# A change to a kernel

A Trainium2 kernel in Tile. Each change is traced through the code before it is run; then its result is given, and at the end why.

## The inputs

From the reference program:

~~~python
kernel_name = 'mk_xattn_ffn_d2_seqx_r4_1d46a8'
~~~

The reference program's inputs, by name, type and shape:

~~~text
x: float32 [2, 1024, 256]
ctx_1024: float32 [2, 77, 256]
fside_1x1xSxS2_0: float32 [1, 1, 1024, 77]
mask_BxSxS2_if1: int32 [2, 1024, 77]
L0_xattn_Wq: float32 [256, 256]
L0_xattn_Wk: float32 [256, 256]
L0_xattn_Wv: float32 [256, 256]
L0_xattn_Wo: float32 [256, 256]
L0_ffn_router_w: float32 [32, 256]
L0_ffn_router_bias: float32 [32]
L0_ffn_gate_w: float32 [32, 128, 256]
L0_ffn_up_w: float32 [32, 128, 256]
L0_ffn_down_w: float32 [32, 256, 128]
L0_ffn_sgate_w: float32 [512, 256]
L0_ffn_sup_w: float32 [512, 256]
L0_ffn_sdown_w: float32 [256, 512]
L1_xattn_Wq: float32 [256, 256]
L1_xattn_bq: float32 [256]
L1_xattn_Wk: float32 [256, 256]
L1_xattn_bk: float32 [256]
L1_xattn_Wv: float32 [256, 256]
L1_xattn_bv: float32 [256]
L1_xattn_Wo: float32 [256, 256]
L1_xattn_bo: float32 [256]
L1_ffn_gate_w: float32 [8, 256]
L1_ffn_gate_b: float32 [8]
L1_ffn_expert_bias: float32 [8]
L1_ffn_w1: float32 [8, 256, 1024]
L1_ffn_b1: float32 [8, 1024]
L1_ffn_w2: float32 [8, 1024, 256]
L1_ffn_b2: float32 [8, 256]
~~~

## The kernel

This version passes the check below. Parts that the changes do not touch are left out, as marked.

~~~python
from contextlib import ExitStack
import concourse.bass as bass
import concourse.bass_isa as bass_isa
import concourse.tile as tile
from concourse import mybir
from concourse.masks import make_identity
from concourse._compat import with_exitstack
F32 = mybir.dt.float32
I32 = mybir.dt.int32
BF16 = mybir.dt.bfloat16
F16 = mybir.dt.float16
AF = mybir.ActivationFunctionType
ALU = mybir.AluOpType
AX = mybir.AxisListType
PSUM = bass.MemoryType.PSUM
P = 128
D = 256
KC = D // P
B = 2
S = 1024
N = B * S
NT = N // P
TPB = S // P
NB = N // 512
H = 16
DH = D // H
HG = 8
NG = H // HG
SK = 77
RW = HG * SK
NV = (RW + P - 1) // P
# ... lines 32 to 35 left out
NP = H // 2
KR = 3 * 2 * DH
VW = DH + 1
VSEG = [(0, 3, 0), (1, 3, 3 * VW), (3, 3, 6 * VW), (4, 3, 9 * VW), (6, 2, 12 * VW)]
VC = 14 * VW
RUNS = [(0, 4), (4, 4), (8, 4), (12, 4)]
NSD = 1
BT = 2
EPS = 1e-5
@with_exitstack
def tile_xattn_ffn(ctx: ExitStack, tc: tile.TileContext, t_in, out):
    nc = tc.nc
    const = ctx.enter_context(tc.tile_pool(name="const", bufs=1))
    small = ctx.enter_context(tc.tile_pool(name="small", bufs=4))
    dram = ctx.enter_context(tc.tile_pool(name="dram", bufs=1, space=bass.MemoryType.DRAM))
    hd = dram.tile([N, D + E0], F32, tag="hd", name="hd")
    hx = dram.tile([N, 2 * D], F32, tag="hx", name="hx")
    yd = dram.tile([NS0 * P, D], F32, tag="yd", name="yd")
    x = const.tile([P, NT, D], F32, tag="x", name="x")
    ctxT = const.tile([P, KC, B, SK], F32, tag="ctx", name="ctx")
    def load_x(t0, t1):
        nc.sync.dma_start(x[:, t0:t1, :], t_in["x"][:, t0:t1, :])
    ident = const.tile([P, P], F32, tag="ident", name="ident")
    make_identity(nc, ident)
    ident_b = const.tile([P, P], BF16, tag="ident_b", name="ident_b")
    nc.vector.tensor_copy(ident_b, ident)
    vmask = const.tile([P, NV, HG], F32, tag="vmask", name="vmask")
# ... lines 63 to 71 left out
    def counter(shape, pattern, base, mult, dt, nm):
        ii = small.tile(shape, I32, tag="cnt_" + nm, name=nm + "i", bufs=1)
        nc.gpsimd.iota(ii, pattern=pattern, base=base, channel_multiplier=mult)
        f = const.tile(shape, dt, tag=nm, name=nm)
        nc.vector.tensor_copy(f, ii)
        return f
# ... lines 78 to 82 left out
    tokx = const.tile([P, NT, TOPK], F16, tag="tokx", name="tokx")
    nc.vector.tensor_copy(tokx, tok1[:, :, None].to_broadcast([P, NT, TOPK]))
    iota_e = const.tile([P, P, 16], F16, tag="iota_e", name="iota_e")
    nc.gpsimd.tensor_copy(iota_e, iota_f[:, :, None].to_broadcast([P, P, 16]))
    ones_b = const.tile([P, 512], BF16, tag="ones_b", name="ones_b")
    nc.gpsimd.memset(ones_b, 1.0)
    ustr = const.tile([P, P], BF16, tag="ustr", name="ustr")
# ... lines 90 to 93 left out
    uu = const.tile([P, 2, E0], BF16, tag="uu", name="uu")
# ... lines 95 to 100 left out
    hp = small.tile([P, 1], I32, tag="hp", name="hp", bufs=1)
    nc.gpsimd.iota(hp, pattern=[[0, 1]], base=0, channel_multiplier=1)
    nc.vector.tensor_scalar(hp, hp, 4, 1, ALU.arith_shift_right, ALU.bitwise_and)
    pmask = const.tile([P, 2], F32, tag="pmask", name="pmask")
    nc.vector.tensor_copy(pmask[:, 1:2], hp)
    nc.vector.tensor_scalar(pmask[:, 0:1], pmask[:, 1:2], -1.0, 1.0, ALU.mult, ALU.add)
    nhalf = const.tile([P, 8], F32, tag="nhalf", name="nhalf")
    nc.gpsimd.memset(nhalf, -0.5)
    selk = const.tile([P, 4, 2, KR], F16, tag="selk", name="selk")
# ... lines 110 to 114 left out
    selv = const.tile([SK, NV, P], F16, tag="selv", name="selv")
# ... lines 116 to 121 left out
    vm = const.tile([P, B * NG, VC // VW], F32, tag="vm", name="vm")
# ... lines 123 to 127 left out
    def load(shape, src, nm):
        d = const.tile(shape, F32, tag=nm, name=nm)
        nc.sync.dma_start(d, src)
        return d
    def ln_begin(t0, nt):
        d = dict(t0=t0, nt=nt)
        for nm, sh in (("st", [P, nt, 6]), ("mv", [P, nt, 2]), ("v", [P, nt]), ("r0", [P, nt]), ("q", [P, nt])):
            d[nm] = small.tile(sh, F32, tag=f"ln{nm}{nt}", name="ln" + nm)
        return d
    def ln_stats(d, i):
        nc.vector.bn_stats(d["st"][:, i, :], x[:, d["t0"] + i, :])
    def ln_aggr(d):
        for i in range(d["nt"]):
            nc.vector.bn_aggr(d["mv"][:, i, :], d["st"][:, i, :])
    def ln_var(d):
        nc.vector.tensor_scalar(d["v"], d["mv"][:, :, 1], EPS, None, ALU.add)
    def ln_root(d):
        nc.gpsimd.tensor_tensor(d["r0"], d["v"], nhalf[:, : d["nt"]], ALU.pow)
    def ln_newton(d, i):
        r0, q = d["r0"], d["q"]
        if i == 0:
            nc.vector.tensor_tensor(q, r0, r0, ALU.mult)
        elif i == 1:
            nc.vector.tensor_tensor(q, q, d["v"], ALU.mult)
        elif i == 2:
            nc.vector.tensor_scalar(q, q, -0.5, 1.5, ALU.mult, ALU.add)
        else:
            nc.vector.tensor_tensor(q, r0, q, ALU.mult)
    def ln_shift(d):
        nc.vector.scalar_tensor_tensor(d["r0"], d["mv"][:, :, 0], -1.0, d["q"], ALU.mult, ALU.mult)
    def ln_apply(d, i, dst):
        nc.scalar.activation(
            dst, x[:, d["t0"] + i, :], AF.Identity,
            bias=d["r0"][:, i : i + 1], scale=d["q"][:, i : i + 1],
        )
    def rows_of(dst, t0, nt):
        return dst[t0 * P : (t0 + nt) * P, :].rearrange("(i p) d -> p i d", p=P)
    def pow2(bound, pool, nm, least):
        n = bound.shape[1]
        b = pool.tile([P, n], F32, tag=nm + "b", name=nm + "b")
        nc.vector.tensor_scalar(b, bound, least, None, ALU.max)
        e = pool.tile([P, n], I32, tag=nm + "e", name=nm + "e")
        nc.vector.tensor_scalar(e, b.bitcast(I32), 0x7F800000, None, ALU.bitwise_and)
        s = pool.tile([P, 2, n], F32, tag=nm + "s", name=nm + "s")
        nc.vector.tensor_scalar(
            s[:, 0, :].bitcast(I32), e, -1.0, float((127 + 127 + 14) << 23), ALU.mult, ALU.add
        )
        nc.vector.tensor_scalar(s[:, 1, :].bitcast(I32), e, -float(14 << 23), None, ALU.add)
        return s[:, 0, :], s[:, 1, :]
    def greatest(src, rows, pool, nm, n=1):
        m = pool.tile([P, 2, n], F32, tag=nm + "m", name=nm + "m")
        if rows < P:
            nc.vector.memset(m[:, 0, :], 0.0)
        nc.vector.tensor_reduce(
            m[:rows, 0, :], src, AX.XY if len(src.shape) == 3 and n == 1 else AX.X, ALU.max,
            apply_absolute_value=True,
        )
        nc.gpsimd.partition_all_reduce(m[:, 1, :], m[:, 0, :], P, bass_isa.ReduceOp.absmax)
        return m[:, 1, :]
    def three_rows(vec, pool, nm):
        v = pool.tile([3, D], F32, tag="tr_v", name=nm + "v")
        nc.sync.dma_start(v, vec.partition_broadcast(3))
        parts = []
        for i in range(3):
            p = pool.tile([3, D], BF16, tag=f"tr_p{i}", name=f"{nm}p{i}")
# ... lines 193 to 196 left out
        r = const.tile([P, D], BF16, tag=nm, name=nm)
# ... lines 198 to 203 left out
    def attn_prep(l, ap, wk, ps, tag, w, maski=None):
        o = {"wq": w[:, 0], "wo": w[:, 3]}
        pk = ps.tile([P, NG, B * SK], F32, tag=tag, name="pk")
# ... lines 207 to 215 left out
        else:
            kT = wk.tile([P, NG, B * SK], F32, tag="kT", name="kT", bufs=1)
# ... lines 218 to 222 left out
        qs = ap.tile([P, 1], F32, tag="qbs", name="qbs")
        if l == 1:
            bb = greatest(bq, P, ap, "bb")
            nc.vector.scalar_tensor_tensor(qs, qb, 256.0, bb, ALU.mult, ALU.add)
        else:
            nc.vector.tensor_scalar(qs, qb, 256.0, None, ALU.mult)
        o["sq"], iq = pow2(qs, ap, "sq", 2.0 ** -15)
        sk, ik = pow2(kb, ap, "sk", 2.0 ** -15)
        k16 = wk.tile([P, 2, NG, B * SK], F16, tag="k16", name="k16", bufs=1)
        nc.scalar.activation(k16[:, 0], kT, AF.Copy, scale=sk)
        nc.vector.scalar_tensor_tensor(k16[:, 1], kT, sk, k16[:, 0], ALU.mult, ALU.subtract)
        beta = ap.tile([P, 1], F32, tag="beta", name="beta")
# ... lines 235 to 237 left out
        KS = ap.tile([KR, NP, 2, B * SK], F16, tag="KS", name=f"KS{l}")
        o["KS"] = KS
        for j0 in range(0, NP, 3):
            n = min(3, NP - j0)
            pr = ps.tile([KR, 3, B * SK], F32, tag=tag, name="pr")
# ... lines 243 to 254 left out
        pv = ps.tile([SK, B, D], F32, tag=tag, name="pv")
# ... lines 256 to 262 left out
        else:
            v = wk.tile([SK, B, D], F32, tag="v", name="v", bufs=1)
# ... lines 265 to 268 left out
        v16 = wk.tile([SK, 2, B * D], F16, tag="v16", name="v16", bufs=1)
# ... lines 270 to 274 left out
        VB = ap.tile([P, 2, B * NG, VC], F16, tag="VB", name=f"VB{l}")
# ... lines 276 to 281 left out
        for hl in range(2):
            for b in range(B):
                pr = ps.tile([P, NG, nseg, DH], F32, tag=tag, name="pr")
# ... lines 285 to 296 left out
        if l == 1:
            o["mask"] = ap.tile([P, NT, SK], BF16, tag="negm", name="negm")
            nc.vector.tensor_scalar(o["mask"], maski, 0.0, -(2.0 ** 100), ALU.is_equal, ALU.mult)
            yield o
    def attention(l, op, sli, pools, hook, add_y=None):
        work, ps_mm, ps_sc, ps_o, ps_r = pools
        if True:
            qd = dram.tile([2, D, N], F16, tag=f"qd{l}", name=f"qd{l}")
            BW = BT * P
            blocks = [dict() for _ in range(NT // BT)]
            def q_gather(m, j):
                for i in range(2):
                    t, k = BT * m + (2 * j + i) % BT, (2 * j + i) // BT
                    nc.gpsimd.indirect_dma_start(
                        x[:, t, :], None, yd,
                        bass.IndirectOffsetOnAxis(ap=sli[:, t, k : k + 1], axis=0),
                        compute_op=ALU.add,
                    )
            def q_stats(i):
                def go(m):
                    if i == 0:
                        blocks[m]["ln"] = ln_begin(BT * m, BT)
                    if l == 1:
                        add_y(BT * m + i)
                    ln_stats(blocks[m]["ln"], i)
                return go
            def q_aggr(m):
                ln_aggr(blocks[m]["ln"])
            def q_var(m):
                ln_var(blocks[m]["ln"])
            def q_root(m):
                ln_root(blocks[m]["ln"])
            def q_newton(i):
                return lambda m: ln_newton(blocks[m]["ln"], i)
            def q_shift(m):
                ln_shift(blocks[m]["ln"])
            def q_apply(i):
                def go(m):
                    d = blocks[m]["ln"]
                    if i == 0:
                        d["h"] = work.tile([P, BT, D], F32, tag="lnh", name="lnh", bufs=2)
                    ln_apply(d, i, d["h"][:, i, :])
                return go
            def q_turn(m):
                hT = work.tile([P, BT, KC, P], F32, tag="hT", name="hT", bufs=2)
                pt = ps_mm.tile([P, BT, KC, P], F32, tag="mm", name="pt")
                h = blocks[m]["ln"]["h"]
                for i in range(BT):
                    for kc in range(KC):
                        nc.tensor.transpose(pt[:, i, kc, :], h[:, i, kc * P : (kc + 1) * P], ident)
                nc.scalar.copy(hT, pt)
                blocks[m]["hT"] = hT
            def q_proj(g):
                def go(m):
                    if g == 0:
                        blocks[m]["pq"] = ps_mm.tile([P, NG, BW], F32, tag="mm", name="pq")
                    pq = blocks[m]["pq"]
                    for kc in range(KC):
                        nc.tensor.matmul(
                            pq[:, g, :].rearrange("p (i c) -> p i c", i=BT),
                            op["wq"][:, kc, g * P : (g + 1) * P],
                            blocks[m]["hT"][:, :, kc, :],
                            start=(kc == 0), stop=(kc == KC - 1 and l == 0),
                        )
                    if l == 1:
# ... lines 362 to 366 left out
            def q_hi(m):
                q16 = work.tile([P, 2, NG, BW], F16, tag="q16", name="q16", bufs=2)
                nc.scalar.activation(q16[:, 0], blocks[m]["pq"], AF.Copy, scale=op["sq"])
                blocks[m]["q16"] = q16
            def q_lo(m):
                q16 = blocks[m]["q16"]
                nc.vector.scalar_tensor_tensor(
                    q16[:, 1], blocks[m]["pq"], op["sq"], q16[:, 0], ALU.mult, ALU.subtract
                )
            def q_lay(m):
                c = slice(m * BW, (m + 1) * BW)
                for hl in range(2):
                    nc.sync.dma_start(
                        qd[hl, :, c].rearrange("(g p) c -> p g c", p=P), blocks[m]["q16"][:, hl]
                    )
            def q_take(m):
                c = slice(m * BW, (m + 1) * BW)
                q = work.tile([KR, NP, BW], F16, tag="QS", name="QS", bufs=2)
                for i, hl in enumerate((0, 0, 1)):
                    nc.sync.dma_start(
                        q[32 * i : 32 * i + 32], qd[hl, :, c].rearrange("(j r) c -> r j c", r=32)
                    )
                blocks[m] = dict(QS=q)
# ... lines 390 to 392 left out
            def scores(u):
                t, g = units[u]
                KS = op["KS"]
                sc = ps_sc.tile([P, HG, P], F32, tag="sc", name="sc")
                q = blocks[t // BT]["QS"]
                c = slice((t % BT) * P, (t % BT + 1) * P)
                for i in range(2):
                    for j in range(2):
                        pr = 4 * g + 2 * i + j
                        nc.tensor.matmul(
                            sc[:, 2 * (2 * i + j) : 2 * (2 * i + j) + 2, :SK], q[:, pr, c],
                            KS[:, pr].rearrange("p i (b k) -> p i b k", b=B)[:, :, t // TPB, :],
                            start=(j == 0), stop=(j == 1 and l == 0),
                        )
                    if l == 1:
# ... lines 408 to 413 left out
            def bias_or_max(u):
                t, g = units[u]
                sck = st[u]["sc"][:, :, :SK]
                a = work.tile([P, HG, SK], F32, tag="a", name="a", bufs=5)
                mx = small.tile([P, HG], F32, tag="mx", name="mx")
                st[u].update(a=a, mx=mx)
                if l == 0:
# ... lines 421 to 423 left out
                    )
                else:
                    nc.vector.tensor_reduce(mx, sck, AX.X, ALU.max)
            def shift(u):
                sc, a, mx = st[u].pop("sc"), st[u]["a"], st[u].pop("mx")
                mxb = mx[:, :, None].to_broadcast([P, HG, SK])
                if l == 0:
                    nc.vector.tensor_reduce(mx, a, AX.X, ALU.max)
                    nc.gpsimd.tensor_tensor(a, a, mxb, ALU.subtract)
                else:
                    nc.vector.tensor_tensor(a, sc[:, :, :SK], mxb, ALU.subtract)
            def exps(u):
                a = st[u]["a"]
                nc.scalar.activation(a, a, AF.Exp, scale=1.0 if l == 0 else op["beta"])
            def weights(u):
                p16 = work.tile([P, 2, NV * P], F16, tag="p16", name="p16")
                nc.vector.memset(p16[:, :, RW:], 0.0)
                st[u]["p16"] = p16
            def high(u):
                nc.scalar.copy(st[u]["p16"][:, 0, :RW], st[u]["a"].rearrange("p h k -> p (h k)"))
            def turn(u):
                a, p16 = st[u].pop("a"), st[u].pop("p16")
                eng = nc.gpsimd
                eng.tensor_tensor(
                    p16[:, 1, :RW], a.rearrange("p h k -> p (h k)"), p16[:, 0, :RW], ALU.subtract
                )
                pT = work.tile([P, 2 * NV, P], F16, tag="pT", name="pT", bufs=5)
                nc.sync.dma_start_transpose(pT, p16.rearrange("p a c -> p (a c)"))
                st[u]["pT"] = pT
            def values(u):
                t, g = units[u]
                q = (t // TPB) * NG + g
                VB = op["VB"]
                pT = st[u].pop("pT")
                po = ps_o.tile([P, HG, VW], F32, tag="po", name="po")
                pf = po.rearrange("p h d -> p (h d)")
                order = [(j, 0, 0) for j in (0, 2, 4, 1, 3)]
                order += [(j, a, b) for j in range(NV) for a, b in ((0, 1), (1, 0))]
                for n, (j, a, b) in enumerate(order):
                    r = min(P, RW - j * P)
                    h0, nh, c0 = VSEG[j]
                    nc.tensor.matmul(
                        pf[:, h0 * VW : (h0 + nh) * VW], pT[:r, a * NV + j, :],
                        VB[:r, b, q, c0 : c0 + nh * VW],
                        start=(n == 0), stop=(n == len(order) - 1),
                    )
                st[u]["po"] = po
            outs = {}
            def recip(u):
                st[u]["rs"] = small.tile([P, HG], F32, tag="rs", name="rs")
                nc.vector.reciprocal(st[u]["rs"], st[u]["po"][:, :, DH])
            def norm(u):
                t, g = units[u]
                s = st.pop(u)
                if g == 0:
                    outs[t] = work.tile([P, D], F32, tag="oN", name="oN")
                nc.vector.tensor_tensor(
                    outs[t][:, g * P : (g + 1) * P].rearrange("p (h d) -> p h d", d=DH),
                    s["po"][:, :, :DH], s["rs"][:, :, None].to_broadcast([P, HG, DH]), ALU.mult,
                )
            def out_turn(t):
                o = outs.pop(t)
                pt = ps_mm.tile([P, KC, P], F32, tag="mm", name="pt")
                for kc in range(KC):
                    nc.tensor.transpose(pt[:, kc, :], o[:, kc * P : (kc + 1) * P], ident)
                oT = work.tile([P, KC, P], F32, tag="oT", name="oT")
                nc.scalar.copy(oT, pt)
                outs[t] = oT
            def out_proj(t):
                oT = outs.pop(t)
                pw = ps_mm.tile([P, D], F32, tag="mm", name="pw")
                for kc in range(KC):
                    nc.tensor.matmul(
                        pw, oT[:, kc, :], op["wo"][:, kc, :],
                        start=(kc == 0), stop=False,
                    )
                if l == 1:
                    nc.tensor.matmul(pw, ones_b[:, :P], op["bo3"], start=False, stop=False)
                nc.tensor.matmul(pw, ident, x[:, t, :], start=False, stop=True)
                outs[t] = pw
            def out_add(t):
                nc.scalar.copy(x[:, t, :], outs.pop(t))
            stages = [
                (0, "A", q_stats(0)), (0, "B", q_stats(1)), (1, "A", q_aggr), (1, "B", q_var),
                (1, "R", q_root), (2, "A", q_newton(0)), (2, "B", q_newton(1)),
                (2, "C", q_newton(2)), (3, "A", q_newton(3)), (3, "B", q_shift), (3, "E", q_apply(0)),
                (3, "E", q_apply(1)), (4, "T", q_turn), (5, "T", q_proj(0)), (5, "T", q_proj(1)),
                (5, "E", q_hi), (6, "A", q_lo), (6, "S", q_lay),
                (7, "S", q_take),
            ]
            lead = 9
            if l == 0:
                stages = [
                    (0, "A", q_stats(0)), (0, "B", q_stats(1)), (1, "A", q_aggr), (1, "B", q_var),
                    (2, "P", q_root), (2, "B", q_newton(0)), (2, "C", q_newton(1)),
                    (3, "A", q_newton(2)), (3, "B", q_newton(3)), (4, "A", q_shift), (4, "E", q_apply(0)),
                    (4, "E", q_apply(1)), (5, "T", q_turn), (6, "T", q_proj(0)), (6, "T", q_proj(1)),
                    (7, "E", q_hi), (8, "A", q_lo), (8, "S", q_lay),
                    (9, "S", q_take),
                ]
                lead = 12
            lag = 5
            per = BT * NG
            ahead = 2 * BT + 1
            first = -lead - (2 if l == 1 else 0)
            def at(i, fn, count=nu):
                if 0 <= i < count:
                    fn(i)
            def at_tile(i, fn):
                if i % 2 == 0:
                    at(i // 2, fn, NT)
            for i in range(first, nu + lag + 6):
                hook(i, 0)
                def extras(place):
                    for m in range(len(blocks)):
                        for after, where, fn in stages:
                            if where == place and after == i - (per * m - lead):
                                fn(m)
                at(i + 1, scores)
                at(i - lag, values)
                at_tile(i - lag - 2, out_turn)
                at_tile(i - lag - 3, out_proj)
                extras("T")
                extras("P")
                at(i - 2, turn)
                at(i, bias_or_max)
                extras("A")
                hook(i, 1)
                at(i, shift)
                at(i - lag, recip)
                extras("B")
                extras("R")
                extras("C")
                at(i - 1, weights)
                at(i - lag, norm)
                at(i - 1, exps)
                extras("E")
                at(i - 1, high)
                at_tile(i - lag - 3, out_add)
                hook(i, 2)
                extras("S")
                if l == 1:
                    if i == first:
                        for j in range(2 * BT):
                            q_gather(0, j)
                    for m in range(1, len(blocks)):
                        j = i - (per * m - lead - ahead)
                        if 0 <= j < 2 * BT:
                            q_gather(m, j)
    def rank(k, g, t0, nt, work, ps):
        ne, kk, mask = k["ne"], k["kk"], k["mask"]
        mk = mask[:, t0 : t0 + nt, :]
        R = ps.tile([P, nt, ne], F32, tag="mm", name="R")
        mms = [(0, ustr, mk)]
        for t in range(nt - 1):
            mms.append((
                t + 1, ones_b[:, :P],
                mask[:, t0 + t : t0 + t + 1, :].to_broadcast([P, nt - 1 - t, ne]),
            ))
        for q in range(g):
            mms.append((0, ones_b[:, :P], k["msum"][:, q, None, :].to_broadcast([P, nt, ne])))
        for n, (t, a, b) in enumerate(mms):
            nc.tensor.matmul(R[:, t:, :], a, b, start=(n == 0), stop=(n == len(mms) - 1))
        with nc.allow_low_precision(reason="integers up to 16"):
            nc.vector.tensor_reduce(
                k["msum"][:, g, :], mk.rearrange("p t e -> p e t"), AX.X, ALU.add
            )
        yield
        Vm = k["Vm"][:, t0 : t0 + nt, :]
        nc.vector.scalar_tensor_tensor(Vm, R, 1.0, mk, ALU.add, ALU.mult)
        m = work.tile([P, nt, 8], F32, tag=f"mr{ne}", name="mr", bufs=1)
        if kk > 1:
            V = work.tile([P, nt, ne], F32, tag=f"Vr{ne}", name="Vr", bufs=1)
            nc.vector.tensor_tensor(V, mk, ebase[:, None, :].to_broadcast([P, nt, ne]), ALU.mult)
            nc.vector.tensor_tensor(V, V, Vm, ALU.add)
            for t in range(nt):
                nc.vector.max(m[:, t, :], V[:, t, :])
        else:
            nc.vector.tensor_reduce(m[:, :, 0:1], Vm, AX.X, ALU.add)
        yield
        pi = work.tile([P, nt, kk], I32, tag=f"pi{ne}", name="pi", bufs=1)
        nc.vector.tensor_scalar(pi, m[:, :, :kk], -1.0, None, ALU.add)
        nc.vector.tensor_scalar(pi, pi, P - 1, None, ALU.bitwise_and)
        pf = work.tile([P, nt * kk], F16, tag=f"pf{ne}", name="pf", bufs=1)
        nc.vector.tensor_copy(pf, pi.rearrange("p t k -> p (t k)"))
        yield
        oa = k["oa"][g]
        sh = [P, P, nt * kk]
        nc.vector.tensor_tensor(
            oa, iota_e[:, :, : nt * kk], pf[:, None, :].to_broadcast(sh), ALU.is_equal
        )
        yield
        tk = tokx[:, t0 : t0 + nt, :kk]
        if kk > 1:
            tk = tk.rearrange("p t k -> p (t k)")
        else:
            tk = tk[:, :, 0]
        nc.vector.tensor_tensor(oa, oa, tk[:, None, :].to_broadcast(sh), ALU.mult)
        yield
    def slots(k, ng, work, ps):
        ne, kk, ns, mask = k["ne"], k["kk"], k["ns"], k["mask"]
        cnt = ps.tile([ne, P], F32, tag="mm", name="cnt")
        for g in range(ng):
            nc.tensor.matmul(
                cnt, k["msum"][:, g, :], ones_b[:, :P], start=(g == 0), stop=(g == ng - 1)
            )
        ci = work.tile([ne, P], I32, tag=f"ci{ne}", name="ci", bufs=1)
        nc.vector.tensor_scalar(ci, cnt, float(P - 1), None, ALU.add)
        nc.vector.tensor_scalar(ci, ci, 7, None, ALU.arith_shift_right)
        cb = work.tile([ne, P], BF16, tag=f"cb{ne}", name="cb", bufs=1)
        nc.vector.tensor_copy(cb, ci)
        po = ps.tile([P, 2, ne], F32, tag="mm", name="po")
        nc.tensor.matmul(po, cb, uu[:ne, :, :ne], start=True, stop=True)
        off = work.tile([P, 2, ne], F32, tag=f"off{ne}", name="off", bufs=1)
        nc.vector.tensor_copy(off, po)
        yield
        ce = work.tile([P, ne], F32, tag=f"ce{ne}", name="ce", bufs=1)
        nc.vector.tensor_scalar(ce, off[:, 1, :], iota_p, None, ALU.is_le)
        es_ = work.tile([P, 1], F32, tag=f"es{ne}", name="es", bufs=1)
        nc.vector.tensor_reduce(es_, ce, AX.X, ALU.add)
        Vm = k["Vm"]
        m = work.tile([P, NT, 8], F32, tag=f"m8{ne}", name="m8", bufs=1)
        for g, (t0, nt) in enumerate(RUNS):
            V = work.tile([P, nt, ne], F32, tag=f"V{ne}", name="V", bufs=2)
# ... lines 648 to 652 left out
            if g == 0:
                nc.vector.tensor_scalar(es_, es_, float(ne - 1), None, ALU.min)
                pe = ps.tile([1, P], F32, tag="mm", name="pe")
# ... lines 656 to 668 left out
        si = work.tile([P, NT, kk], I32, tag=f"si{ne}", name="si", bufs=1)
        nc.vector.tensor_scalar(si, sli, 7, None, ALU.arith_shift_right)
        sf = work.tile([P, NT * kk], F16, tag=f"sf{ne}", name="sf", bufs=1)
        nc.vector.tensor_copy(sf, si.rearrange("p t k -> p (t k)"))
        yield
        mp = ps.tile([P, ns], F32, tag="mm", name="mp")
        for g, (t0, nt) in enumerate(RUNS):
            n = nt * kk
            ob = work.tile([P, ns, n], F16, tag=f"ob{ne}", name="ob", bufs=1)
# ... lines 678 to 681 left out
            for i in range(n):
                nc.tensor.matmul(
                    mp, k["oa"][g][:, :, i], ob[:, :, i],
                    start=(g == 0 and i == 0), stop=(g == ng - 1 and i == n - 1),
                )
            yield
# ... lines 688 to 690 left out
    def slot_tiles(pool, ne, kk, ns):
        k = dict(ne=ne, kk=kk, ns=ns)
        k["sli"] = const.tile([P, NT, kk], I32, tag=f"sli{ne}", name="sli")
        k["tok"] = const.tile([P, ns], F32, tag=f"tok{ne}", name="tok")
        k["gi"] = const.tile([P, ns], I32, tag=f"gi{ne}", name="gi")
        k["ei"] = const.tile([1, P], I32, tag=f"ei{ne}", name="ei")
        k["mask"] = pool.tile([P, NT, ne], BF16, tag=f"mask{ne}", name="mask")
        k["msum"] = pool.tile([P, len(RUNS), ne], BF16, tag=f"msum{ne}", name="msum")
        k["Vm"] = pool.tile([P, NT, ne], F32, tag=f"Vm{ne}", name="Vm")
        k["oa"] = [
            pool.tile([P, P, nt * kk], F16, tag=f"oa{ne}_{g}", name="oa")
# ... lines 702 to 704 left out
    def shared_weights(wk):
        o = {}
        wsh = wk.tile([P, 3, 1024], F32, tag="wsh", name="wsh")
        nc.sync.dma_start(wsh, t_in["w_shared"])
        wr = wk.tile([P, KC * E0], F32, tag="wr0", name="wr0")
# ... lines 710 to 712 left out
        m = pers.tile([P, 2, 4], F32, tag="wsm", name="wsm")
# ... lines 714 to 722 left out
        il = pers.tile([P, 4], F32, tag="wil", name="wil")
        nc.vector.tensor_scalar(il, inv, 2.0 ** -11, None, ALU.mult)
        gu = pers.tile([P, 1], F32, tag="wgu", name="wgu")
# ... lines 726 to 728 left out
        o["cu"] = pers.tile([P, 1], F32, tag="wcu", name="wcu")
        nc.vector.tensor_scalar(o["cu"], il[:, 1:2], sh, None, ALU.mult)
        o["iy"] = pers.tile([P, 1], F32, tag="wiy", name="wiy")
# ... lines 732 to 734 left out
        w16 = pers.tile([P, 2, 3, 1024], F16, tag="w16", name="w16")
        wr16 = pers.tile([P, 2, KC, E0], F16, tag="wr16", name="wr16")
# ... lines 737 to 746 left out
    HL = ((0, 0), (0, 1), (1, 0))
    def turned(h, ps):
        pt = ps.tile([P, 2, D], F32, tag="mm", name="pt")
        for a in range(2):
            for kc in range(KC):
                nc.tensor.transpose(
                    pt[:, a, kc * P : (kc + 1) * P], h[:, a, kc * P : (kc + 1) * P], ident
                )
        return pt
# ... lines 756 to 771 left out
    def route0(k, t0, nt, hT, work, ps):
        o, sc, G, m8, mask = k["sw"], k["sc"], k["G"], k["m8"], k["mask"]
        d = ln_begin(t0, nt)
        yield from ln_steps(d)
        hs = []
        for i in range(0, nt, 2):
            h = work.tile([P, 2, D], F32, tag="lnh", name="lnh", bufs=2)
# ... lines 779 to 795 left out
        pl = ps.tile([P, nt, E0], F32, tag="mm", name="pl")
        for i in range(nt):
            for n, (a, b) in enumerate(HL):
                for kc in range(KC):
                    nc.tensor.matmul(
                        pl[:, i, :], hT[:, i, a, kc, :], o["wr"][:, b, kc, :],
                        start=(n == 0 and kc == 0), stop=(n == 2 and kc == KC - 1),
                    )
        yield
        sh = [P, nt, E0]
        ts = slice(t0, t0 + nt)
        s = work.tile(sh, F32, tag="rs", name="rs", bufs=1)
# ... lines 808 to 810 left out
        m = small.tile([P, nt], F32, tag=f"rm{nt}", name="rm")
# ... lines 812 to 816 left out
        sm = small.tile([P, nt], F32, tag=f"rsm{nt}", name="rsm")
# ... lines 818 to 822 left out
        mx = work.tile([P, nt, 8], F32, tag="mx8", name="mx8", bufs=1)
# ... lines 824 to 827 left out
        left = work.tile([P, nt, E0 + 4], F32, tag="left", name="left", bufs=1)
        for i in range(nt):
            nc.vector.match_replace(left[:, i, :], m8[:, t0 + i, :], sc[:, t0 + i, :], -8.0)
        sm = small.tile([P, nt], F32, tag=f"rsn{nt}", name="rsn")
# ... lines 832 to 835 left out
    def gates0(sm, p, G, ts, sh):
        nc.vector.tensor_scalar(sm, sm, 1e-12, None, ALU.max)
        nc.vector.reciprocal(sm, sm)
        nc.vector.tensor_tensor(G[:, ts, :], p, sm[:, :, None].to_broadcast(sh), ALU.mult)
        nc.sync.dma_start(rows_of(hd[:, D:], ts.start, ts.stop - ts.start), G[:, ts, :])
    NHC = HS0 // P
    def shared_products(o, hT, i, c, dst):
        for q, (a, b) in enumerate(HL):
            for kc in range(KC):
                nc.tensor.matmul(
                    dst.rearrange("p (t n) -> p t n", t=4),
                    o["w"][:, b, i, kc * HS0 + c * P : kc * HS0 + (c + 1) * P],
                    hT[:, :, a, kc, :],
                    start=(q == 0 and kc == 0), stop=(q == 2 and kc == KC - 1),
                )
    def shared_gate(o, hT, sg, ps, tag):
        for c in range(0, NHC, 2):
            pg = ps.tile([P, 2, 512], F32, tag=tag, name="pg")
            for a in range(2):
                shared_products(o, hT, 0, c + a, pg[:, a, :])
            yield
            nc.scalar.activation(sg[:, c : c + 2, :], pg, AF.Silu, scale=o["ig"])
            yield
    def shared_rest(o, hT, sg, wk, ps, tag, done):
        h16 = wk.tile([P, 2, NHC, 512], F16, tag="h16", name="h16", bufs=1)
        w16 = o["w"]
        gs = {}
        for c in range(NHC + 1):
            if c < NHC:
                if sg is None:
                    pg = ps.tile([P, 512], F32, tag=tag, name="pg")
                    shared_products(o, hT, 0, c, pg)
                    gs[c] = wk.tile([P, 512], F32, tag="ssg", name="ssg", bufs=2)
                    nc.scalar.activation(gs[c], pg, AF.Silu, scale=o["ig"])
                else:
                    gs[c] = sg[:, c, :]
                pu = ps.tile([P, 512], F32, tag=tag, name="pu")
                shared_products(o, hT, 1, c, pu)
            yield
            if c > 0:
                nc.vector.tensor_tensor(
                    h16[:, 1, c - 1, :], gs[c - 1], h16[:, 0, c - 1, :], ALU.subtract
                )
            if c < NHC:
                nc.vector.scalar_tensor_tensor(gs[c], pu, o["cu"], gs[c], ALU.mult, ALU.mult)
                nc.scalar.copy(h16[:, 0, c, :], gs[c])
            yield
        for i in range(0, 4, 2):
            py = ps.tile([P, 2, D], F32, tag=tag, name="py")
            for a in range(2):
                for q, (u, v) in enumerate(HL):
                    for c in range(NHC):
                        nc.tensor.matmul(
                            py[:, a, :], h16[:, u, c, (i + a) * P : (i + a + 1) * P],
                            w16[:, v, 2, c * D : (c + 1) * D],
                            start=(q == 0 and c == 0), stop=(q == 2 and c == NHC - 1),
                        )
            yield
            done(i, py)
            yield
    def experts0(k, w0, es, hook):
        work = es.enter_context(tc.tile_pool(name="f0s", bufs=3))
        ps_t = es.enter_context(tc.tile_pool(name="f0_t", bufs=2, space=PSUM))
        ps_u = es.enter_context(tc.tile_pool(name="f0_u", bufs=2, space=PSUM))
        ps_e = es.enter_context(tc.tile_pool(name="f0_e", bufs=1, space=PSUM))
        ps_o = es.enter_context(tc.tile_pool(name="f0_o", bufs=2, space=PSUM))
        st = {}
        def take(s):
            hs = work.tile([P, D + E0], F32, tag="hs", name="hs", bufs=7)
            nc.gpsimd.indirect_dma_start(
                hs, None, hd, bass.IndirectOffsetOnAxis(ap=k["gi"][:, s : s + 1], axis=0),
            )
            st[s] = dict(h=hs)
        def turn(s):
            pt = ps_t.tile([P, KC, P], F32, tag="pt", name="pt")
            for kc in range(KC):
                nc.tensor.transpose(pt[:, kc, :], st[s]["h"][:, kc * P : (kc + 1) * P], ident)
            hT = work.tile([P, KC, P], F32, tag="hsT", name="hsT")
            nc.vector.tensor_copy(hT, pt)
            st[s]["hT"] = hT
        def up(s):
            e = regs[s]
            pu = ps_u.tile([P, 2, F0], F32, tag="pu", name="pu")
# ... lines 919 to 923 left out
            sg = work.tile([P, F0], F32, tag="sg", name="sg")
            nc.scalar.activation(sg, pu[:, 0, :], AF.Silu)
            he = work.tile([P, F0], F32, tag="he", name="he")
            nc.vector.tensor_tensor(he, sg, pu[:, 1, :], ALU.mult)
            st[s]["he"] = he
        def mid(s):
            pt = ps_e.tile([P, P], F32, tag="pe", name="pe")
            nc.tensor.transpose(pt, st[s]["he"], ident)
            heT = work.tile([P, P], F32, tag="heT", name="heT")
            nc.vector.tensor_copy(heT, pt)
            st[s]["heT"] = heT
        def down(s):
            e = regs[s]
            po = ps_o.tile([P, D], F32, tag="po", name="po")
            nc.tensor.matmul(
                po, st[s]["heT"], w0[:, bass.ds(e, 1), 2 * D : 3 * D], start=True, stop=True
            )
            y = work.tile([P, D], F32, tag="y", name="y")
            gate = st[s]["h"][:, D:][:, bass.ds(regs_a[s], 1)]
            nc.scalar.activation(y, po, AF.Copy, scale=gate)
            nc.sync.dma_start(yd[s * P : (s + 1) * P, :], y)
            del st[s]
        regs, regs_a = {}, {}
        RB = 8
        def get_regs(s):
            n = min(RB, NS0 - s)
            for r, e in ((regs, mybir.EngineType.PE), (regs_a, mybir.EngineType.Activation)):
                v = nc.values_load_multi_w_load_instructions(
                    k["ei"][0:1, s : s + n], min_val=0, max_val=E0 - 1, engines=[e],
                    skip_runtime_bounds_check_because="a count of at most 31 experts",
                )[1]
                for i in range(n):
                    r[s + i] = v[i]
# ... lines 957 to 960 left out
        for s in range(NS0 + 2):
            if s % RB == RB // 2 and s + RB // 2 < NS0:
                get_regs(s + RB // 2)
            if s + 4 < NS0:
# ... lines 965 to 974 left out
    def route1(k, t0, nt, work, ps):
# ... lines 976 to 978 left out
        s = work.tile([P, nt, E1], F32, tag="gl", name="gl", bufs=2)
        hs = []
        for i in range(0, nt, 2):
            h = work.tile([P, 2, D], F32, tag="lnh", name="lnh", bufs=2)
# ... lines 983 to 987 left out
        hT = work.tile([P, nt, D], F32, tag="hTr", name="hTr", bufs=1)
# ... lines 989 to 993 left out
        pl = ps.tile([P, nt, E1], F32, tag="mm", name="pl")
# ... lines 995 to 1004 left out
        m = small.tile([P, nt], F32, tag=f"fm{nt}", name="fm")
# ... lines 1006 to 1010 left out
        cm = small.tile([P, nt], F32, tag=f"fc{nt}", name="fc")
# ... lines 1012 to 1016 left out
    def experts1(k, es):
        wp = es.enter_context(tc.tile_pool(name="f1w", bufs=3))
        work = es.enter_context(tc.tile_pool(name="f1s", bufs=2))
        ps_t = es.enter_context(tc.tile_pool(name="f1_t", bufs=2, space=PSUM))
        ps_h = es.enter_context(tc.tile_pool(name="f1_h", bufs=4, space=PSUM))
        ps_o = es.enter_context(tc.tile_pool(name="f1_o", bufs=2, space=PSUM))
# ... lines 1023 to 1028 left out
        def weights(s):
            w = wp.tile([P, 2 * 2048 + nf], F32, tag="w1", name="w1")
            b2 = wp.tile([P, D], F32, tag="b2", name="b2")
            nc.sync.dma_start(w, t_in["w_exp1"][:, bass.ds(ev[s], 1), :])
            nc.sync.dma_start(b2, t_in["b2"][bass.ds(ev[s], 1), :].partition_broadcast(P))
            st.setdefault(s, {}).update(w=w, b2=b2)
        def take(s):
            hs = wp.tile([P, 2 * D], F32, tag="hs", name="hs", bufs=5)
            nc.gpsimd.indirect_dma_start(
                hs, None, hx, bass.IndirectOffsetOnAxis(ap=k["gi"][:, s : s + 1], axis=0),
            )
            st.setdefault(s, {})["h"] = hs
        def turn(s):
            u = st[s]
            pt = ps_t.tile([P, KC, P], F32, tag="pt", name="pt")
            for kc in range(KC):
                nc.tensor.transpose(pt[:, kc, :], u["h"][:, kc * P : (kc + 1) * P], ident)
            hT = work.tile([P, KC, P], F32, tag="hsT", name="hsT")
            nc.vector.tensor_copy(hT, pt)
            xb = work.tile([P, D], F32, tag="xb", name="xb")
            nc.gpsimd.tensor_tensor(xb, u["h"][:, D:], u["b2"], ALU.add)
            u.update(xb=xb, hT=hT)
        def up(s):
            u = st[s]
            w, hT = u["w"], u["hT"]
            h1 = work.tile([P, nf, P], F32, tag="h1", name="h1")
            for f in range(nf):
                ph = ps_h.tile([P, P], F32, tag="ph", name="ph")
# ... lines 1057 to 1062 left out
                if f % 2:
                    nc.vector.tensor_scalar(h1[:, f, :], ph, b, 0.0, ALU.add, ALU.max)
                else:
                    nc.scalar.activation(h1[:, f, :], ph, AF.Relu, bias=b)
            u["h1"] = h1
        def down(s):
            u = st.pop(s)
            po = ps_o.tile([P, D], F32, tag="po", name="po")
# ... lines 1071 to 1075 left out
            y = work.tile([P, D], F32, tag="y", name="y")
# ... lines 1077 to 1084 left out
        so = const.tile([P, NS1], F32, tag="sof", name="sof")
        nc.vector.tensor_scalar(so, k["tok"], 0.0, float(N + 1), ALU.is_equal, ALU.mult)
        nc.vector.tensor_tensor(so, so, k["tok"], ALU.add)
        k["so"] = const.tile([P, NS1], I32, tag="soi", name="soi")
# ... lines 1089 to 1105 left out
    def attn_pools(es, l):
        return (
            es.enter_context(tc.tile_pool(name=f"at{l}", bufs=3)),
            es.enter_context(tc.tile_pool(name=f"at{l}_mm", bufs=2, space=PSUM)),
            es.enter_context(tc.tile_pool(name=f"at{l}_sc", bufs=2, space=PSUM)),
            es.enter_context(tc.tile_pool(name=f"at{l}_o", bufs=1, space=PSUM)),
            es.enter_context(tc.tile_pool(name=f"at{l}_r", bufs=1, space=PSUM)),
        )
    def weave(main, fill, each=1):
        for n, _ in enumerate(main):
            if n % each == 0:
                next(fill, None)
    def runs(gens):
        gens = list(gens)
        at = [0]
        def step(i):
            while at[0] < len(gens):
                if i is not None and i < 8 * at[0] + 15:
                    return
                if next(gens[at[0]], gens) is gens:
                    at[0] += 1
                elif i is not None:
                    return
        return step
    def chain(*gens):
        for g in gens:
            yield from g
    ctx.enter_context(tc.manual_schedule())
    pers = ctx.enter_context(tc.tile_pool(name="pers", bufs=1))
    hTb = pers.tile([P, NT - 4 * NSD, 2, KC, P], F16, tag="hTb", name="hTb")
    es_d, es_w = ExitStack(), ExitStack()
    dp = es_d.enter_context(tc.tile_pool(name="dsp", bufs=1))
    k0 = slot_tiles(dp, E0, TOPK, NS0)
    k0["sc"] = dp.tile([P, NT, E0 + 4], F32, tag="sc", name="sc")
    k0["m8"] = dp.tile([P, NT, 8], F32, tag="m8r", name="m8r")
    for i in range(4):
        nc.gpsimd.memset(k0["sc"][:, :, E0 + i : E0 + i + 1], -2.0 - i)
        nc.gpsimd.memset(k0["m8"][:, :, 4 + i : 5 + i], -2.0 - i)
    k0["G"] = dp.tile([P, NT, E0], F32, tag="G", name="G")
    hTa = dp.tile([P, 4 * NSD, 2, KC, P], F16, tag="hTa", name="hTa")
    def hTs(t0, nt):
        if t0 < 4 * NSD:
            return hTa[:, t0 : t0 + nt]
        return hTb[:, t0 - 4 * NSD : t0 - 4 * NSD + nt]
    with ExitStack() as es:
        ap = es.enter_context(tc.tile_pool(name="at0c", bufs=1))
        pools = attn_pools(es, 0)
        w = ap.tile([P, 4, KC, D], F32, tag="w_att", name="w_att0")
        wl = lambda q, c: q.dma_start(w[:, c], t_in["attn_w0"][:, c])
        load_x(0, BT)
        wl(nc.scalar, 1)
        nc.scalar.dma_start(ctxT, t_in["ctxT"])
        wl(nc.sync, 0)
        wl(nc.scalar, 2)
        load_x(BT, 2 * BT)
        fside = ap.tile([P, TPB, SK], F32, tag="fside", name="fside")
        nc.scalar.dma_start(fside, t_in["fside"])
        load_x(2 * BT, 4 * BT)
        wl(nc.scalar, 3)
        load_x(4 * BT, NT)
        sw = shared_weights(ap)
        k0["sw"] = next(sw)
        bq = load([P, NG], t_in["bqr"], "bq")
        bk = load([P, NG], t_in["bkr"], "bk")
        bv = load([P, D], t_in["bv"].partition_broadcast(P), "bv")
        wr1 = load([P, KC, E1], t_in["w_gate1"], "wr1")
        gb1 = load([P, E1], t_in["gate_b"].partition_broadcast(P), "gb1")
        eb1 = load([P, E1], t_in["expert_bias"].partition_broadcast(P), "eb1")
        prep = attn_prep(0, ap, ap, pools[1], "mm", w)
        op0 = next(prep)
        op0["bias"] = fside
        steps = {-5: 1, -4: 3, -3: 1, -2: 9}
        early = runs(
            chain(route0(k0, t0, nt, hTs(t0, nt), dp, pools[4]), rank(k0, g, t0, nt, dp, pools[4]))
            for g, (t0, nt) in enumerate(RUNS[:-1])
        )
        def hook0(i, place):
            if place == 0:
                for _ in range(steps.get(i, 0)):
                    next(prep, None)
                if i >= -3 and i % 2:
                    next(sw, None)
            early(i)
        attention(0, op0, None, pools, hook0)
        early(None)
    w0p = es_w.enter_context(tc.tile_pool(name="f0w", bufs=1, side="right"))
    w0 = w0p.tile([P, E0, 3 * D], F32, tag="w0", name="w0")
    for q in range(8):
        nc.sync.dma_start(w0[:, 4 * q : 4 * q + 4, :], t_in["w_exp0"][:, 4 * q : 4 * q + 4, :])
    with ExitStack() as es:
        wk = es.enter_context(tc.tile_pool(name="sh", bufs=1))
        ps = es.enter_context(tc.tile_pool(name="d_mm", bufs=3, space=PSUM))
        pss = es.enter_context(tc.tile_pool(name="d_s", bufs=4, space=PSUM))
        def add_x(i, py):
            nc.vector.scalar_tensor_tensor(
                x[:, i : i + 2, :], py, k0["sw"]["iy"], x[:, i : i + 2, :], ALU.mult, ALU.add
            )
        fill = shared_rest(k0["sw"], hTs(0, 4), None, wk, pss, "s", add_x)
        g = len(RUNS) - 1
        t0, nt = RUNS[g]
        weave(
            chain(
                route0(k0, t0, nt, hTs(t0, nt), dp, ps), rank(k0, g, t0, nt, dp, ps),
                slots(k0, len(RUNS), wk, ps),
            ),
            fill, 2,
        )
        for _ in fill:
            pass
    es_d.close()
    with ExitStack() as es:
        ap = es.enter_context(tc.tile_pool(name="at1c", bufs=1))
        w = ap.tile([P, 4, KC, D], F32, tag="w_att", name="w_att1")
        nc.sync.dma_start(w, t_in["attn_w1"])
        op1 = {}
        with ExitStack() as e2:
            wk = e2.enter_context(tc.tile_pool(name="ap1", bufs=1))
            ps = e2.enter_context(tc.tile_pool(name="ap1_ps", bufs=1, space=PSUM))
            maski = wk.tile([P, NT, SK], I32, tag="maski", name="maski")
            nc.sync.dma_start(maski, t_in["mask"])
            prep = attn_prep(1, ap, wk, ps, "mm", w, maski)
            def hook1(s):
                if s == 3:
                    op1["bq3"] = three_rows(t_in["bq"], wk, "bq3")
                if s == 5:
                    op1["bo3"] = three_rows(t_in["bo"], wk, "bo3")
                if s >= 8 and s % 3 == 0:
                    op1.update(next(prep, op1))
            experts0(k0, w0, e2, hook1)
        es_w.close()
        dp = es_w.enter_context(tc.tile_pool(name="f1d", bufs=1, side="right"))
        k1 = slot_tiles(dp, E1, 1, NS1)
        with ExitStack() as e2:
            wk = e2.enter_context(tc.tile_pool(name="sh1", bufs=1))
            pools = attn_pools(e2, 1)
            sg = [wk.tile([P, NHC, 512], F32, tag=f"sg{n}", name="sg") for n in range(NB - 1)]
            ysh = {}
            def keep_y(n):
                def done(i, py):
                    if i == 0:
                        ysh[n] = wk.tile([P, 4, D], F32, tag="ysh", name="ysh", bufs=2)
                    nc.scalar.activation(ysh[n][:, i : i + 2, :], py, AF.Copy, scale=k0["sw"]["iy"])
                return done
            gates = [
                shared_gate(k0["sw"], hTs(4 * n, 4), sg[n - 1], pools[2], "sc") for n in range(1, NB)
            ]
            fill_r = [
                shared_rest(k0["sw"], hTs(4 * n, 4), sg[n - 1], wk, pools[4], "mm", keep_y(n))
                for n in range(1, NB)
            ]
            fill_a = chain(gates[0], fill_r[0])
            def add_y(t):
                if t >= 4:
                    nc.vector.tensor_tensor(x[:, t, :], x[:, t, :], ysh[t // 4][:, t % 4, :], ALU.add)
            early = runs(
                chain(route1(k1, t0, nt, dp, pools[4]), rank(k1, g, t0, nt, dp, pools[4]))
                for g, (t0, nt) in enumerate(RUNS[:-1])
            )
            def hook2(i, place):
                if i == -10:
                    for _ in fill_a:
                        pass
                    for _ in gates[1]:
                        pass
                elif i == -4 and place == 2:
                    for _ in gates[2]:
                        pass
                elif 0 <= i < 14 and place:
                    next(fill_r[1 + i // 7], None)
                early(i)
            attention(1, op1, k0["sli"], pools, hook2, add_y)
            early(None)
    with ExitStack() as e2:
        ps = e2.enter_context(tc.tile_pool(name="g_mm", bufs=4, space=PSUM))
        g = len(RUNS) - 1
        t0, nt = RUNS[g]
        for _ in chain(
            route1(k1, t0, nt, dp, ps), rank(k1, g, t0, nt, dp, ps), slots(k1, len(RUNS), dp, ps)
        ):
            pass
    with ExitStack() as es:
        for _ in experts1(k1, es):
            pass
    es_w.close()
def _layout(i):
    import numpy as np
    i = {k: np.asarray(v) for k, v in i.items()}
    def rows(a):
        c = a.shape[0] // P
        return a.reshape(c, P, -1).transpose(1, 0, 2)
    a = {}
    a["x"] = rows(i["x"].reshape(N, D))
    ct = i["ctx_1024"].reshape(B * SK, D).T
    a["ctxT"] = rows(ct).reshape(P, KC, B, SK)
    for l in range(2):
        ws = [rows(i[f"L{l}_xattn_W{c}"].T) for c in "qkvo"]
        a[f"attn_w{l}"] = np.stack(ws, axis=1)
    a["fside"] = rows(i["fside_1x1xSxS2_0"].reshape(S, SK))
    a["w_shared"] = np.stack(
        [rows(i[f"L0_ffn_{c}_w"].T).reshape(P, 1024) for c in ("sgate", "sup", "sdown")], axis=1
    )
    a["w_router"] = rows(i["L0_ffn_router_w"].T)
    a["router_bias"] = i["L0_ffn_router_bias"]
    def experts_in(w):
        return w.transpose(2, 0, 1).reshape(KC, P, E0, F0).transpose(1, 2, 0, 3).reshape(P, E0, D)
    gu = np.stack([experts_in(i[f"L0_ffn_{c}_w"]).reshape(P, E0, KC, F0) for c in ("gate", "up")], axis=3)
    a["w_exp0"] = np.concatenate(
        [gu.reshape(P, E0, 2 * D), i["L0_ffn_down_w"].transpose(2, 0, 1)], axis=2
    )
    a["mask"] = rows(i["mask_BxSxS2_if1"].reshape(N, SK))
    a["bqr"] = i["L1_xattn_bq"].reshape(NG, P).T
    a["bkr"] = i["L1_xattn_bk"].reshape(NG, P).T
    a["bv"] = i["L1_xattn_bv"]
    a["bq"] = i["L1_xattn_bq"]
    a["bo"] = i["L1_xattn_bo"]
    a["w_gate1"] = rows(i["L1_ffn_gate_w"].T)
    a["gate_b"] = i["L1_ffn_gate_b"]
    a["expert_bias"] = i["L1_ffn_expert_bias"]
    w1 = i["L1_ffn_w1"].reshape(E1, KC, P, F1).transpose(2, 0, 1, 3).reshape(P, E1, 2048)
    w2 = i["L1_ffn_w2"].reshape(E1, F1 // P, P, D).transpose(2, 0, 1, 3).reshape(P, E1, 2048)
    b1 = i["L1_ffn_b1"].reshape(E1, F1 // P, P).transpose(2, 0, 1)
    a["w_exp1"] = np.concatenate([w1, w2, b1], axis=2)
    a["b2"] = i["L1_ffn_b2"]
    return {k: np.ascontiguousarray(v) for k, v in a.items()}
def kernel(**inputs):
    import concourse.bacc as _bacc
    import concourse.tile as _tile
    from concourse import mybir as _mybir
    from concourse.bass_utils import run_bass_kernel_spmd as _run
    nc = _bacc.Bacc("TRN2", target_bir_lowering=False, num_devices=1)
    arrays, t_in = {}, {}
    for name, a in _layout(inputs).items():
        arrays[f"in_{name}_dram"] = a
        t_in[name] = nc.dram_tensor(
            f"in_{name}_dram", a.shape, _mybir.dt.from_np(a.dtype), kind="ExternalInput"
        ).ap()
    out = nc.dram_tensor("out_0_dram", (N, D), F32, kind="ExternalOutput").ap()
    with _tile.TileContext(nc) as tc:
        tile_xattn_ffn(tc, t_in, out)
    r = _run(nc, [arrays], core_ids=[0])
    return r.results[0]["out_0_dram"].reshape(B, S, D)
~~~

## The check

Each version is built for the chip and then run in the instruction-level simulator with its race detector on. The run must end, and the outputs must be finite and agree with the reference within bounds. A version can fail by a data race, a semaphore race, a deadlock, NaN or inf, wrong values, a read of memory that it has not written, or a refusal by the build. The simulator fills memory that was never written with NaN and refuses most reads of bytes that still belong to an earlier tile. Tile gives a tile its slot at its first write; tiles of one tag take their slots in the order in which the code first writes them, while other ready work may be reordered; a deadlock over slots is found when the kernel is built. The race detector takes semaphore waits and drains, with what follows from them, as order. Queue order serves between TensorE's matmuls and transposes, except in the row-tile case below; on another engine it does not order a compute instruction's write after an earlier compute instruction's read, whatever the distance. It also counts as data races, when nothing orders them, two engines on one PSUM bank and 32-partition quadrant, reads included; two matmuls from different row tiles of one tiling mode into one bank and quadrant; and two Pool instructions in which different Q7 cores both read or both write the same 16 partitions, the cores being counted from each operand's start partition. A wait on an engine's compute instruction covers its earlier compute instructions. Most reads of SBUF or PSUM bytes last written under another tensor's name are refused, padding included.

## Change 1, to the kernel above

~~~diff
--- before.py
+++ after.py
@@ -536,8 +536,9 @@
                 hook(i, 0)
                 def extras(place):
                     for m in range(len(blocks)):
+                        begin = per * m - lead - (1 if m == 1 else 0)
                         for after, where, fn in stages:
-                            if where == place and after == i - (per * m - lead):
+                            if where == place and after == i - begin:
                                 fn(m)
                 at(i + 1, scores)
                 at(i - lag, values)
@@ -1250,7 +1251,9 @@
                 shared_gate(k0["sw"], hTs(4 * n, 4), sg[n - 1], pools[2], "sc") for n in range(1, NB)
             ]
             fill_r = [
-                shared_rest(k0["sw"], hTs(4 * n, 4), sg[n - 1], wk, pools[4], "mm", keep_y(n))
+                shared_rest(
+                    k0["sw"], hTs(4 * n, 4), sg[n - 1], wk, pools[1 if n == 1 else 4], "mm", keep_y(n)
+                )
                 for n in range(1, NB)
             ]
             fill_a = chain(gates[0], fill_r[0])
@@ -1262,15 +1265,17 @@
                 for g, (t0, nt) in enumerate(RUNS[:-1])
             )
             def hook2(i, place):
-                if i == -10:
+                if i == -10 and place == 0:
                     for _ in fill_a:
                         pass
                     for _ in gates[1]:
                         pass
+                    for _ in range(2):
+                        next(gates[2])
                 elif i == -4 and place == 2:
                     for _ in gates[2]:
                         pass
-                elif 0 <= i < 14 and place:
+                elif 2 <= i < 14 and (place or i < 5):
                     next(fill_r[1 + i // 7], None)
                 early(i)
             attention(1, op1, k0["sli"], pools, hook2, add_y)
~~~

### Trace

1. Hunks in order.
   - Hunk 1, `extras`: block m=1 begins one trip earlier in both layers. It touches `ps_mm` tag "mm", the `small` ln tags, `lnh`, `hT`, `q16` and `QS`.
   - Hunk 2: `fill_r[0]` (n=1) takes its PSUM tiles from `pools[1]` (bufs=2) instead of `pools[4]` (bufs=1), tag "mm".
   - Hunk 3a, `hook2`: the i=-10 work runs only at place 0, plus two `next(gates[2])`. This touches `sg[2]` and `pools[2]` tag "sc".
   - Hunk 3b: the window for `fill_r[1]` and `fill_r[2]` changes from `0 <= i < 14 and place` to `2 <= i < 14 and (place or i < 5)`. This touches `h16`, `pools[4]` "mm" and `ysh`.

2. Hunk 1, layer 0 timing. per = 4 and lead = 12, so begin is -12 for m=0, -9 for m=1 (was -8) and -4 for m=2. Since `first` is -12, no stage of m=1 is skipped. Block 1 runs stats at -9, root at -7, apply at -5, turn at -4, proj at -3, hi at -2, lo at -1 and take at 0. Is `QS` (bufs=2) safe? Takes fall at -3, 0 and 5. Block 0's four units are scored at trips -1 to 2, before the third take at 5. Block 1's first scores come at trip 3. `q16` is first written at -5, -2 and 3, and each is laid out one trip after hi. `lnh` is written at -8, -5 and 0. The ln smalls have four slots for at most three open blocks. All of these close.

3. Hunk 1, layer 0 PSUM. `ps_mm` has two slots, shared with `attn_prep`. At -4, `pt` of block 1 is written before `q_lo` of block 0 at place "A"; together they are two tiles. At -2, nine `next(prep, None)` calls are made while `pq` of block 1 is open until -1. Can prep live with one slot? In layer 1 the same generator gets `ap1_ps` with bufs=1, so there each of its "mm" tiles is finished before the next is first written. The layer-0 branches and the yields of `attn_prep` are partly left out, so whether a prep tile stays open at the end of -4 cannot be seen. If one did, the transposes of block 1 would wait for `q_lo` of block 0, whose inputs `pq` and `q16[:, 0]` come from earlier trips. No printed VectorE work between the two needs a later matmul, so no cycle appears.

4. Hunk 1, layer 1. lead = 9 gives begin -9 for m=0 and -6 for m=1 (was -5). Do the accumulating gathers of block 1 still precede its statistics? Their offset is `i - (4 - 9 - 5)`, so j = 0..3 falls at i = -10, -9, -8, -7, each at the end of its trip. `q_stats(0)` is now at -6, place "A". The last gather (j=3, at -7) is still traced before it, and Tile makes the reader wait for the DMA. `add_y` does nothing for t = 2, 3. Block 1's tiles in `ps_mm` are at -2 (`pt`) and -1 to 0 (`pq`), after block 0's lo at -3 and before any `out_turn`, which starts at 7. Closed by those counts.

5. Hunk 2. `pu` is [P, 512] F32 and `py` is [P, 2, 256] F32, 2 KiB each, the bank size of `ps_mm`'s existing `pt`. PSUM stays at 2 + 2·2 + 1 + 1 = 8 banks, which is the bank count the Trainium skill gives in "PSUM — Partial Sum Buffer". At i=-10 no other `ps_mm` tile is open, and `fill_r[0]` runs to its end there. `keep_y(1)` therefore writes all four rows of `ysh[1]`. No fault.

6. Hunk 3a. Later places of i=-10 previously iterated exhausted generators, so restricting them to place 0 loses nothing. What do two `next(gates[2])` calls do? The first issues the products for c=0 and c=1; the second issues the Silu into `sg[2][:, 0:2, :]`. The generator has four yields, so no StopIteration arises. The rest runs at -4, place 2, and `fill_r[2]` reads `sg[2]` only from i=7. `pools[2]` has two slots of two banks, and the first `scores` is at trip -1. Closed.

7. Hunk 3b: how many steps does `shared_rest` need? `w_shared` has 1024 columns, indexed `kc * HS0 + c * P` with KC = 2; `c * D` over NHC chunks fits the same 1024. So HS0 = 512 and NHC = 4. The loop `for c in range(NHC + 1)` has five trips of two yields: 10. The loop `for i in range(0, 4, 2)` has two trips of two yields: 4. That makes 14 yields. `done(0, py)` runs during step 12 and `done(2, py)` during step 14.

8. Steps supplied before the change: for i = 0..6, places 1 and 2 give 7·2 = 14, exactly enough for `fill_r[1]`. After the change `1 + i // 7` selects `fill_r[1]` for i = 2..6. Trips 2, 3 and 4 give three steps each (9), and trips 5 and 6 give two each (4). The total is 13. Step 12 falls at i=6 place 1, and step 13, at place 2, issues only the `py` matmuls for rows 2 and 3. At i=7 the index moves to `fill_r[2]`.

9. Does another line finish `fill_r[1]`? `fill_a` chains only `gates[0]` and `fill_r[0]`. After `attention`, only `early(None)` runs, which drives `route1` and `rank`. Nothing resumes `fill_r[1]`, so `done(2, py)` for n=2 is never traced and `ysh[2][:, 2:4, :]` has no writer. `fill_r[2]` gets 7·2 = 14 steps over i = 7..13 and completes.

10. Who reads those bytes? `add_y(t)` reads `ysh[t // 4][:, t % 4, :]`. For t = 8, 9 (block 4, begin 7) it reads rows 0 and 1, written at i=6. For t = 10, 11 (block 5, begin 20 - 9 = 11) it reads rows 2 and 3 of `ysh[2]`. Could the slot hold this tile's data some other way? `ysh` has bufs=2, and only `keep_y`'s activation writes the tag, under each tile's own name. `ysh[2]` has either a fresh slot or the one `ysh[1]` used. In both cases the half holds unwritten bytes or bytes of an earlier tensor in that space. The VectorE `tensor_tensor` at i=11 reads them.

11. Ranking. The slot use of step 3 shows no cycle in the printed lines, and the gather order, PSUM sizes and gate steps close. The missing fourteenth step is certain on every schedule: rows 2 and 3 of `ysh[2]` are read at block 5 with no write to them. The forecast is a refused read of unwritten or stale memory, met before any NaN could be judged at the output.

Verdict before the run: it reads memory that it has not written, or goes out of bounds (chance of passing: 3 in 100).

### Result

The version read memory that it had not written, or went out of bounds.

~~~text
RuntimeError: Attempt to read data for sbuf tensor ysh_6434 (id: 1122) accessed memory that's potentially conflicting with
  - w0_2373 (line 1193, id: 405)
~~~

## Trying a fix

Steps 8 to 10 found it: thirteen steps leave rows 2 and 3 of `ysh[2]` unwritten. The tensor read is ysh_6434, id 1122; its bytes conflict with w0_2373, id 405, from line 1193. A fourteenth step is needed before i=7, so `i < 5` must become `i < 6`.

~~~diff
--- before.py
+++ after.py
@@ -1276,5 +1276,5 @@
                     for _ in gates[2]:
                         pass
-                elif 2 <= i < 14 and (place or i < 5):
+                elif 2 <= i < 14 and (place or i < 6):
                     next(fill_r[1 + i // 7], None)
                 early(i)
~~~

Trips 2 to 5 now give three steps each and trip 6 gives two: fourteen, so `done(2, py)` is traced at i=6, place 2, before the reads at i=11. `fill_r[2]` keeps its fourteen steps, and its `ysh` tile comes at i=12, after the last reader of `ysh[1]`. No space is added. The remaining risk is a race from the earlier block 1 or the moved PSUM pool, which the refused read may have hidden. Chance of passing: 90 in 100.

The patched version passed the check.

The run confirms that fourteen steps close the fault and that the changed version's hunks pass together; none was run alone, and the patched version was not run on a chip. The patch cures the fault and gives up no part of the change. "`i < 5` must become `i < 6`" is too strong: a place-0 step at i=6, or one at i=1 for `fill_r[1]`, would also supply the missing step.

## Why change 1 failed

The rule that decides the case is in the code: a generator's tail is traced only if something steps it that far, and the last of `shared_rest`'s steps holds a write. The check then refuses the stale bytes.

A chip would be harmed too, because the write is absent from the program and leftover bytes would be added to `x` for tiles 10 and 11 (not run).

The trace in hindsight. The forecast was right, and steps 7 to 10 decided it. Step 10 left open whether the half was unwritten or stale; the message settles it as stale bytes. Step 3 rested on left-out lines of `attn_prep`; the patched version keeps the earlier start of block 1 and passed, so its doubt about a slot cycle is settled as well. The NHC in step 7 was derived from printed shapes, not guessed.

To carry over. When a change moves the window that steps a generator by hand, count its yields against the `next` calls it gets before the index moves on, and check that every step that holds a write, the last one included, is reached before that write's reader.
